# A change to a kernel

A Trainium2 kernel in Tile. Each change is traced through the code before it is run; then its result is given, and at the end why.

## The kernel

This version passes the check below.

~~~python
from contextlib import ExitStack
import concourse.bass as bass
import concourse.tile as tile
from concourse import mybir
from concourse._compat import with_exitstack
from concourse.masks import make_identity
F32 = mybir.dt.float32
F16 = mybir.dt.float16
BF16 = mybir.dt.bfloat16
I32 = mybir.dt.int32
AF = mybir.ActivationFunctionType
ALU = mybir.AluOpType
AX = mybir.AxisListType
NEG_SLOPE = 0.2
EPS_DEN = 1e-16
EPS_LN = 1e-5
NO_EDGE = -1e30
@with_exitstack
def kernel_body(
    ctx: ExitStack,
    tc: tile.TileContext,
    x: bass.AP,
    src: bass.AP,
    dst: bass.AP,
    w1: bass.AP,
    a_src1: bass.AP,
    a_dst1: bass.AP,
    b1: bass.AP,
    w2: bass.AP,
    a_src2: bass.AP,
    a_dst2: bass.AP,
    b2: bass.AP,
    out: bass.AP,
):
    nc = tc.nc
    P = 128
    N, D = x.shape
    H = a_src1.shape[0]
    E = src.shape[0]
    NT = N // P
    DC = D // P
    HALF = D // 2
    EC = E // P
    EH = EC // 2
    HK = DC // 2
    HN = N // 2
    L, R = slice(0, HALF), slice(HALF, D)
    assert N == NT * P and NT == 4 and D == DC * P and E == EC * P and EC == 2 * EH and EH <= P
    assert N <= 512 and HALF <= 512 and DC == 2 * HK
    const = ctx.enter_context(tc.tile_pool(name="const", bufs=1))
    keep = ctx.enter_context(tc.tile_pool(name="keep", bufs=1))
    wpool = ctx.enter_context(tc.tile_pool(name="weights", bufs=1))
    hpool = ctx.enter_context(tc.tile_pool(name="hpool", bufs=2))
    small = ctx.enter_context(tc.tile_pool(name="small", bufs=4))
    mm = ctx.enter_context(tc.tile_pool(name="mm", bufs=5, space=bass.MemoryType.PSUM))
    tr = ctx.enter_context(tc.tile_pool(name="tr", bufs=2, space=bass.MemoryType.PSUM))
    bc = ctx.enter_context(tc.tile_pool(name="bc", bufs=1, space=bass.MemoryType.PSUM))
    ctx.enter_context(tc.manual_schedule())
    def row_bcast(ap_row):
        return bass.AP(tensor=ap_row.tensor, offset=ap_row.offset, ap=[[0, P], [1, D]])
    idx_i = const.tile([EH, 2, 2, P], I32, name="idx_i")
    for j, v in enumerate((dst, src)):
        nc.sync.dma_start(idx_i[:, j], v.rearrange("(r c p) -> c r p", p=P, c=EH))
    def load_x():
        t_ = hpool.tile([P, NT, D], F32, name="hs")
        for t in range(NT):
            nc.sync.dma_start(t_[:, t, :], x[t * P:(t + 1) * P, :])
        return t_
    x_sb = load_x()
    W1, W2, A = {}, {}, {}
    def load_w(W, h, slot, block):
        W[h] = []
        for r in range(2):
            w = wpool.tile([P, HK, D], F32, name=f"{slot}{r}")
            for k in range(HK):
                nc.sync.dma_start(w[:, k, :], block(r * HK + k))
            W[h].append(w)
    def load_w1(h, slot="w1"):
        load_w(W1, h, slot, lambda k: w1[k * P:(k + 1) * P, h * D:(h + 1) * D])
    def load_w2(h):
        load_w(W2, h, "w2", lambda k: w2[h * D + k * P:h * D + (k + 1) * P, :])
    def load_a(h, a_s, a_d):
        A[h] = []
        for name, a in (("a_s", a_s), ("a_d", a_d)):
            v = wpool.tile([P, D], F32, name=name, bufs=2)
            nc.sync.dma_start(v, row_bcast(a))
            A[h].append(v)
    load_w1(0)
    b1_rows = const.tile([H * DC, P], F32, name="b1_rows")
    nc.sync.dma_start(b1_rows, b1.rearrange("(j p) -> j p", p=P))
    load_w1(1, "w2")
    load_a(0, a_src1[0], a_dst1[0])
    load_a(1, a_src1[1], a_dst1[1])
    b2_bc = const.tile([P, D], F32, name="b2_bc")
    nc.sync.dma_start(b2_bc, row_bcast(b2))
    nodes = const.tile([P, N], F16, name="nodes")
    nc.gpsimd.iota(nodes, pattern=[[1, N]], base=0, channel_multiplier=0,
                   allow_small_or_imprecise_dtypes=True)
    ident = const.tile([P, P], F32, name="ident")
    make_identity(nc, ident)
    eps_ln = const.tile([P, 1], F32, name="eps_ln")
    nc.vector.memset(eps_ln, EPS_LN)
    ones = const.tile([P, 1], F32, name="ones")
    nc.vector.memset(ones, 1.0)
    far = const.tile([P, 1], F32, name="far")
    nc.vector.memset(far, -NO_EDGE)
    idx_f = const.tile([EH, 2, 2, P], F32, name="idx_f")
    nc.vector.tensor_copy(idx_f, idx_i)
    idx = const.tile([P, 2, EC], F32, name="idx")
    psi = tr.tile([P, 512], F32, name="tr")
    for j in range(2):
        for r in range(2):
            nc.tensor.transpose(psi[:, (2 * j + r) * EH:(2 * j + r + 1) * EH], idx_f[:, j, r, :],
                                ident[:EH, :EH])
    nc.vector.tensor_copy(idx, psi[:, :2 * EC].rearrange("p (j c) -> p j c", j=2))
    B = 32
    W = 2 * B
    first = [min(max(round(((c + 0.5) * P * N / E) / B - 1), 0), N // B - 2) for c in range(EC)]
    base = const.tile([P, EC], F32, name="base")
    runs = []
    for c in range(EC):
        if not runs or first[c] != first[runs[-1][0]]:
            runs.append([c, c])
        runs[-1][1] = c + 1
    for lo, hi in runs:
        nc.gpsimd.memset(base[:, lo:hi], float(first[lo] * B))
    rel = const.tile([P, EC], F16, name="rel")
    nc.vector.tensor_tensor(rel, idx[:, 0, :], base, op=ALU.subtract)
    below = const.tile([P, EC], F16, name="below")
    nc.vector.tensor_scalar(below, rel, 0.0, None, op0=ALU.is_lt)
    stray = const.tile([P, 1], F32, name="stray")
    nc.vector.scalar_tensor_tensor(below, rel, float(W), below, op0=ALU.is_ge, op1=ALU.add,
                                   accum_out=stray)
    pst = tr.tile([P, 512], F32, name="tr")
    nc.tensor.matmul(pst[:1, :1], stray, ones, start=True, stop=True)
    flag = const.tile([1, 1], I32, name="flag")
    nc.vector.tensor_copy(flag, pst[:1, :1])
    cnt = keep.tile([P, NT, N], F32, name="cnt")
    absent = keep.tile([P, NT, N], BF16, name="absent")
    xT = keep.tile([P, DC, N], F32, name="xT")
    xS = keep.tile([P, 3, HK, HN], F32, name="xS")
    scr = keep.tile([P, D], BF16, name="scr")
    def left(aT, s):
        a11, a12 = aT[:, :HK, :HN], aT[:, HK:, :HN]
        a21, a22 = aT[:, :HK, HN:], aT[:, HK:, HN:]
        tt = nc.vector.tensor_tensor
        return dict(P1=a11, P2=a12, P3=s[:, 2], P4=a22, P5=s[:, 0], P6=s[:, 1], P7=a21), [
            lambda: tt(s[:, 0], a21, a22, op=ALU.add),
            lambda: tt(s[:, 1], s[:, 0], a11, op=ALU.subtract),
            lambda: tt(a21, a11, a21, op=ALU.subtract),
            lambda: tt(s[:, 2], a12, s[:, 1], op=ALU.subtract),
        ]
    def right(W_, slot):
        lo, hi = W_
        b11, b12, b21, b22 = lo[:, :, L], lo[:, :, R], hi[:, :, L], hi[:, :, R]
        t1, t2, t4 = (wpool.tile([P, HK, HALF], F32, name=f"{slot}t{j}") for j in (1, 2, 4))
        tt = nc.vector.tensor_tensor
        return dict(P1=b11, P2=b21, P3=b22, P4=t4, P5=t1, P6=t2, P7=b12), [
            lambda: tt(t1, b12, b11, op=ALU.subtract),
            lambda: tt(t2, b22, t1, op=ALU.subtract),
            lambda: tt(b12, b22, b12, op=ALU.subtract),
            lambda: tt(t4, b21, t2, op=ALU.subtract),
        ]
    def product(ps, A_, B_, p, i, start):
        for k in range(HK):
            nc.tensor.matmul(ps[:, :HALF], A_[p][:, k, i * P:(i + 1) * P], B_[p][:, k, :],
                             start=start and k == 0, stop=k == HK - 1, skip_group_check=True)
    HS, AL, BC = {}, {}, {}
    def new_alpha(h):
        AL[h] = (small.tile([P, NT], F32, name="al_s"), small.tile([P, NT], F32, name="al_d"))
    def logits(h, feats, t):
        for al, a, sign in zip(AL[h], A[h], (1.0, -1.0)):
            nc.vector.scalar_tensor_tensor(scr, feats[:, t, :], sign, a, op0=ALU.mult,
                                           op1=ALU.mult, accum_out=al[:, t:t + 1])
    def projection(h, XA, B_):
        HS[h] = hs = hpool.tile([P, NT, D], F32, name="hs")
        new_alpha(h)
        bank = {}
        add = nc.vector.tensor_tensor
        def pair(p, i, start, empty):
            def multiply():
                if start:
                    bank[i] = mm.tile([P, 512], F32, name="mm")
                product(bank[i], XA, B_, p, i, start)
            return multiply, lambda: empty(i, bank[i][:, :HALF])
        steps = [
            ("P1", True, lambda i, ps: nc.scalar.copy(hs[:, 2 + i, L], ps)),
            ("P2", False, lambda i, ps: nc.scalar.copy(hs[:, i, L], ps)),
            ("P6", True, lambda i, ps: add(hs[:, i, R], hs[:, 2 + i, L], ps, op=ALU.add)),
            ("P7", True, lambda i, ps: add(hs[:, 2 + i, R], hs[:, i, R], ps, op=ALU.add)),
            ("P4", False, lambda i, ps: add(hs[:, 2 + i, L], hs[:, i, R], ps, op=ALU.add)),
            ("P5", True, lambda i, ps: add(hs[:, 2 + i, R], hs[:, 2 + i, R], ps, op=ALU.add)),
            ("P3", False, lambda i, ps: add(hs[:, i, R], hs[:, i, R], ps, op=ALU.add)),
        ]
        return [pair(p, i, start, empty) for p, start, empty in steps for i in range(2)]
    def second(h, A_, B_):
        bank = {}
        def pair(p, i, start, acc, new):
            def multiply():
                if start:
                    bank[i] = mm.tile([P, 512], F32, name="mm")
                product(bank[i], A_, B_, p, i, start)
            def empty():
                a, ps = acc(i), bank[i][:, :HALF]
                if new and h == 0:
                    nc.vector.tensor_copy(a, ps)
                else:
                    nc.vector.tensor_tensor(a, a, ps, op=ALU.add)
            return multiply, empty
        steps = [
            ("P1", True, lambda i: u2[:, i, :], True),
            ("P2", False, lambda i: h2[:, i, L], True),
            ("P6", True, lambda i: u2[:, i, :], False),
            ("P7", True, lambda i: h2[:, 2 + i, R], True),
            ("P4", False, lambda i: h2[:, 2 + i, L], True),
            ("P5", True, lambda i: h2[:, 2 + i, R], False),
            ("P3", False, lambda i: h2[:, i, R], True),
        ]
        return [pair(p, i, *rest) for p, *rest in steps for i in range(2)]
    for k in range(DC):
        ps = tr.tile([P, 512], F32, name="tr")
        for t in range(NT):
            nc.tensor.transpose(ps[:, t * P:(t + 1) * P], x_sb[:, t, k * P:(k + 1) * P], ident)
        nc.scalar.copy(xT[:, k, :], ps[:, :N])
    b1T = const.tile([P, H * DC], F32, name="b1T")
    nb1T = const.tile([P, H * DC], F32, name="nb1T")
    psb = bc.tile([P, 512], F32, name="bc")
    nc.tensor.transpose(psb[:, :H * DC], b1_rows, ident[:H * DC, :H * DC])
    def counted(t, ps):
        nc.scalar.copy(cnt[:, t, :], ps[:, :N])
        nc.scalar.activation(absent[:, t, :], ps[:, :N], AF.Relu, bias=far, scale=NO_EDGE)
    def whole_projection(h):
        HS[h] = hs = hpool.tile([P, NT, D], F32, name="hs")
        new_alpha(h)
        bank = {}
        def step(t, cols, k):
            def multiply():
                if k == 0:
                    bank[t, cols.start] = mm.tile([P, 512], F32, name="mm")
                ps = bank[t, cols.start][:, :HALF]
                nc.tensor.matmul(ps, xT[:, k, t * P:(t + 1) * P], W1[h][k // HK][:, k % HK, cols],
                                 start=k == 0, stop=k == DC - 1)
                if k == DC - 1:
                    nc.scalar.copy(hs[:, t, cols], ps)
            return multiply
        return [step(t, cols, k) for t in (2, 3, 0, 1) for cols in (L, R) for k in range(DC)]
    with tc.tile_pool(name="onehot", bufs=4) as ohp:
        order = []
        for g in range(NT):
            rs = [list(range(lo, hi)) for lo, hi in runs if lo * NT // EC == g]
            while any(rs):
                order.append([r.pop(0) for r in rs if r])
        hits = {}
        for c in range(EC):
            for k in range(2):
                hits[first[c] + k] = hits.get(first[c] + k, 0) + 1
        todo = dict(hits)
        cps, done = {}, 0
        od = ohp.tile([P, EC, W], BF16, name="odw", bufs=1)
        def destinations(lo, hi):
            nc.vector.tensor_tensor(od[:, lo:hi, :],
                                    rel[:, lo:hi].unsqueeze(2).to_broadcast([P, hi - lo, W]),
                                    nodes[:, :W].unsqueeze(1).to_broadcast([P, hi - lo, W]),
                                    op=ALU.is_equal)
        def sources(wave):
            hot = {}
            for c in wave:
                hot[c] = ohp.tile([P, N], BF16, name="os", bufs=24)
                nc.vector.tensor_scalar(hot[c], nodes, idx[:, 1, c:c + 1], None, op0=ALU.is_equal)
            return hot
        def count(wave, hot):
            nonlocal done
            for k in range(2):
                for c in wave:
                    b = first[c] + k
                    t, r = b * B // P, b * B % P
                    if t not in cps:
                        cps[t] = tr.tile([P, 512], F32, name="tr")
                    nc.tensor.matmul(cps[t][r:r + B, :N], od[:, c, k * B:(k + 1) * B], hot[c],
                                     start=todo[b] == hits[b], stop=todo[b] == 1,
                                     tile_position=(0, r), skip_group_check=True)
                    todo[b] -= 1
            while done < NT and all(todo[b] == 0 for b in range(done * P // B, (done + 1) * P // B)):
                counted(done, cps[done])
                done += 1
        XA, xsums = left(xT, xS)
        B1, tsums = right(W1[1], "w2")
        steps = whole_projection(0)
        extra = {3: xsums[:1], 4: xsums[1:2], 8: tsums[:1], 10: tsums[1:2], 12: tsums[2:3], 14: tsums[3:],
                 16: [lambda: logits(0, HS[0], 2)], 23: [lambda: logits(0, HS[0], 3)],
                 25: xsums[2:3], 26: xsums[3:], 29: [lambda: logits(0, HS[0], 0)]}
        quarter = EC // NT
        destinations(0, quarter)
        destinations(quarter, 2 * quarter)
        pos = 0
        for w, wave in enumerate(order):
            if w in (4, 10):
                lo = (2 if w == 4 else 3) * quarter
                destinations(lo, lo + quarter)
            hot = sources(wave)
            if w == 6:
                again = nc.values_load(flag[:1, :1], min_val=0, max_val=E)
            for f in extra.pop(w, []):
                f()
            want = min(4 + (w + 1) * len(steps) // len(order), len(steps))
            while pos < want:
                steps[pos]()
                pos += 1
            count(wave, hot)
        assert not extra and pos == len(steps) and done == NT
        logits(0, HS[0], 1)
        nc.vector.tensor_copy(b1T, psb[:, :H * DC])
        nc.vector.tensor_scalar(nb1T, b1T, -1.0, None, op0=ALU.mult)
        with tc.If(again != 0):
            for t in range(NT):
                ps = mm.tile([P, 512], F32, name="mm")
                for c in range(EC):
                    o1 = ohp.tile([P, P], BF16, name="od")
                    o2 = ohp.tile([P, N], BF16, name="os", bufs=24)
                    nc.vector.tensor_scalar(o1, nodes[:, t * P:(t + 1) * P], idx[:, 0, c:c + 1], None,
                                            op0=ALU.is_equal)
                    nc.vector.tensor_scalar(o2, nodes, idx[:, 1, c:c + 1], None, op0=ALU.is_equal)
                    nc.tensor.matmul(ps[:, :N], o1, o2, start=c == 0, stop=c == EC - 1)
                counted(t, ps)
    late = ctx.enter_context(tc.tile_pool(name="late", bufs=1))
    h2 = late.tile([P, NT, D], F32, name="h2")
    u2 = late.tile([P, 2, HALF], F32, name="u2")
    gT = late.tile([P, DC, N], F32, name="gT")
    gS = late.tile([P, 3, HK, HN], F32, name="gS")
    PT = late.tile([P, NT, N], F32, name="PT")
    work = ctx.enter_context(tc.tile_pool(name="work", bufs=2))
    def spread(h):
        BC[h] = bc.tile([P, 512], F32, name="bc")
        for t in range(NT):
            nc.tensor.transpose(BC[h][:, t * P:(t + 1) * P],
                                AL[h][0][:, t:t + 1].to_broadcast([P, P]), ident)
    def scores(h, t):
        q = work.tile([P, N], F32, name="q", bufs=4)
        nc.scalar.activation(q, BC[h][:, :N], AF.Identity, bias=AL[h][1][:, t:t + 1], scale=-1.0)
        nc.vector.scalar_tensor_tensor(q, q, NEG_SLOPE, q, op0=ALU.mult, op1=ALU.min)
        nmax = small.tile([P, 1], F32, name="nmax")
        nc.vector.tensor_tensor_reduce(out=q, in0=q, in1=absent[:, t, :], scale=1.0, scalar=-NO_EDGE,
                                       op0=ALU.add, op1=ALU.min, accum_out=nmax)
        nc.scalar.activation(q, q, AF.Exp, bias=nmax, scale=-1.0)
        return q
    def weigh(q, t, scale=True):
        den = small.tile([P, 1], F32, name="den")
        nc.vector.scalar_tensor_tensor(q, q, 1.0, cnt[:, t, :], op0=ALU.mult, op1=ALU.mult,
                                       accum_out=den)
        rden = small.tile([P, 1], F32, name="rden")
        nc.vector.tensor_scalar(rden, den, EPS_DEN, None, op0=ALU.add)
        nc.vector.reciprocal(rden, rden)
        if scale:
            nc.vector.tensor_scalar(q, q, rden, None, op0=ALU.mult)
        return rden
    def turn(q, t):
        ps = tr.tile([P, 512], F32, name="tr")
        for s in range(NT):
            nc.tensor.transpose(ps[:, s * P:(s + 1) * P], q[:, s * P:(s + 1) * P], ident)
        nc.scalar.copy(PT[:, :, t * P:(t + 1) * P], ps[:, :N].rearrange("p (s d) -> p s d", d=P))
    def aggregate(h, c):
        ps = mm.tile([P, 512], F32, name="mm")
        for s in range(NT):
            nc.tensor.matmul(ps[:, :N], HS[h][:, s, c * P:(c + 1) * P], PT[:, s, :],
                             start=(s == 0), stop=(s == NT - 1))
        j = h * DC + c
        neg = work.tile([P, N], F32, name="neg")
        pos = work.tile([P, N], F32, name="pos")
        nc.scalar.activation(neg, ps[:, :N], AF.Relu, bias=nb1T[:, j:j + 1], scale=-1.0)
        nc.scalar.activation(pos, ps[:, :N], AF.Relu, bias=b1T[:, j:j + 1])
        nc.scalar.activation(neg, neg, AF.Exp, scale=-1.0)
        return lambda: nc.vector.scalar_tensor_tensor(gT[:, c, :], neg, -1.0, pos, op0=ALU.add, op1=ALU.add)
    pairs = projection(1, XA, B1)
    q = []
    for n, (multiply, empty) in enumerate(pairs):
        multiply()
        if n == 1:
            spread(0)
        if 2 <= n < 6:
            q.append(scores(0, n - 2))
        if 4 <= n < 8:
            weigh(q[n - 4], n - 4)
        empty()
        if n in (7, 9, 11, 13):
            turn(q[(n - 7) // 2], (n - 7) // 2)
        if n in (11, 13):
            logits(1, HS[1], 2 + (n - 11) // 2)
    load_w2(0)
    B2, pending = right(W2[0], "w2")
    for h in range(H):
        last = h == H - 1
        if h + 2 < H:
            load_w1(h + 2)
            load_a(h + 2, a_src1[h + 2], a_dst1[h + 2])
        elif h + 2 == H:
            load_a(H, a_src2[0], a_dst2[0])
            new_alpha(H)
        else:
            xr = load_x()
        GA, gsums = left(gT, gS)
        finish = []
        for c in range(DC):
            finish.append(aggregate(h, c))
            if c:
                finish.pop(0)()
            if not last and c in (0, 2):
                logits(h + 1, HS[h + 1], c // 2)
            if c > 1 and pending:
                pending.pop(0)()
        pairs = second(h, GA, B2)
        for m, _ in pairs[:2]:
            m()
        pairs[0][1]()
        finish.pop(0)()
        gsums[0]()
        gsums[1]()
        pairs[1][1]()
        if not last:
            spread(h + 1)
        pairs[2][0]()
        gsums[2]()
        pairs[3][0]()
        gsums[3]()
        pairs[2][1]()
        pairs[3][1]()
        q = []
        for n in range(2, 7):
            for m, _ in pairs[2 * n:2 * n + 2]:
                m()
            if not last:
                if n < 6:
                    q.append(scores(h + 1, n - 2))
                if n > 2:
                    weigh(q[n - 3], n - 3)
            for i, (_, e) in enumerate(pairs[2 * n:2 * n + 2]):
                e()
                if last and n >= 4:
                    c, u = ((h2[:, 2 + i, L], u2[:, i, :]), (h2[:, 2 + i, R], u2[:, i, :]),
                            (h2[:, i, R], u2[:, i, :]))[n - 4]
                    nc.vector.tensor_tensor(c, c, u, op=ALU.add)
                    if n > 4:
                        logits(H, h2, 2 + i if n == 5 else i)
        if last:
            break
        if h + 1 < H:
            load_w2(h + 1)
        if h + 2 < H:
            B_, sums = right(W1[h + 2], "w1")
            pairs = projection(h + 2, XA, B_)
            B2, sums2 = right(W2[h + 1], "w2")
            for n in range(14):
                pairs[n][0]()
                if n < 2:
                    sums[2 * n]()
                    sums[2 * n + 1]()
                pairs[n][1]()
                if n in (1, 3, 5, 7):
                    turn(q[n // 2], n // 2)
                if n in (8, 9, 10, 12):
                    sums2.pop(0)()
                if n in (11, 13):
                    logits(h + 2, HS[h + 2], 2 + (n - 11) // 2)
        else:
            for t in range(NT):
                turn(q[t], t)
            B2, sums2 = right(W2[h + 1], "w2")
            for f in sums2:
                f()
    for t in range(NT):
        nc.gpsimd.tensor_tensor(xr[:, t, :], xr[:, t, :], b2_bc, op=ALU.add)
    spread(H)
    y = hpool.tile([P, NT, D], F32, name="hs")
    mv = small.tile([P, NT, nc.vector.BN_AGGR_DIM], F32, name="mv")
    q = [scores(H, 0), scores(H, 1)]
    rden = [weigh(q[0], 0, scale=False)]
    for t in range(NT):
        turn(q[t], t)
        if t + 2 < NT:
            q.append(scores(H, t + 2))
        if t + 1 < NT:
            rden.append(weigh(q[t + 1], t + 1, scale=False))
        st = small.tile([P, 2, nc.vector.BN_STATS_DIM], F32, name="st")
        for g, cols in enumerate((L, R)):
            ps = mm.tile([P, 512], F32, name="mm")
            for s in range(NT):
                nc.tensor.matmul(ps[:, :HALF], PT[:, s, t * P:(t + 1) * P], h2[:, s, cols],
                                 start=(s == 0), stop=(s == NT - 1))
            nc.vector.scalar_tensor_tensor(y[:, t, cols], ps[:, :HALF], rden[t], xr[:, t, cols],
                                           op0=ALU.mult, op1=ALU.add)
            nc.vector.bn_stats(st[:, g, :], y[:, t, cols])
        nc.vector.bn_aggr(mv[:, t, :], st)
    rstd = small.tile([P, NT], F32, name="rstd")
    nc.scalar.activation(rstd, mv[:, :, 1], AF.Sqrt, bias=eps_ln)
    nc.vector.reciprocal(rstd, rstd)
    for t in range(NT):
        nc.vector.tensor_scalar(y[:, t, :], y[:, t, :], mv[:, t, 0:1], rstd[:, t:t + 1],
                                op0=ALU.subtract, op1=ALU.mult)
        nc.sync.dma_start(out[t * P:(t + 1) * P, :], y[:, t, :])
_INS = ['x', 'src', 'dst', 'L0_gnn_W1', 'L0_gnn_a_src1', 'L0_gnn_a_dst1', 'L0_gnn_b1',
        'L0_gnn_W2', 'L0_gnn_a_src2', 'L0_gnn_a_dst2', 'L0_gnn_b2']
_OUTS = [((512, 768), 'float32')]
def kernel(**inputs):
    import numpy as _np
    import concourse.bacc as _bacc
    import concourse.tile as _tile
    from concourse import mybir as _mybir
    from concourse.bass_utils import run_bass_kernel_spmd as _run
    nc = _bacc.Bacc("TRN2", target_bir_lowering=False, num_devices=1)
    arrays, args = {}, []
    for name in _INS:
        a = _np.ascontiguousarray(inputs[name])
        arrays[f"in_{name}_dram"] = a
        args.append(nc.dram_tensor(f"in_{name}_dram", a.shape, _mybir.dt.from_np(a.dtype), kind="ExternalInput").ap())
    for i, (shape, dtype) in enumerate(_OUTS):
        dt = _mybir.dt.from_np(_np.dtype(dtype))
        args.append(nc.dram_tensor(f"out_{i}_dram", shape, dt, kind="ExternalOutput").ap())
    with _tile.TileContext(nc) as tc:
        kernel_body(tc, *args)
    r = _run(nc, [arrays], core_ids=[0])
    got = tuple(r.results[0][f"out_{i}_dram"] for i in range(len(_OUTS)))
    return got[0]
~~~

## The check

Each version is built for the chip and then run in the instruction-level simulator with its race detector on. The run must end, and the outputs must be finite and agree with the reference within bounds. A version can fail by a data race, a semaphore race, a deadlock, NaN or inf, wrong values, a read of memory that it has not written, or a refusal by the build. The simulator fills memory that was never written with NaN and refuses most reads of bytes that still belong to an earlier tile. Tile gives a tile its slot at its first write; tiles of one tag take their slots in the order in which the code first writes them, while other ready work may be reordered; a deadlock over slots is found when the kernel is built.

## Change 1, to the kernel above

~~~diff
--- before.py
+++ after.py
@@ -66,7 +66,6 @@
         for t in range(NT):
             nc.sync.dma_start(t_[:, t, :], x[t * P:(t + 1) * P, :])
         return t_
-    x_sb = load_x()
     W1, W2, A = {}, {}, {}
     def load_w(W, h, slot, block):
         W[h] = []
@@ -85,7 +84,15 @@
             v = wpool.tile([P, D], F32, name=name, bufs=2)
             nc.sync.dma_start(v, row_bcast(a))
             A[h].append(v)
-    load_w1(0)
+    x_sb = hpool.tile([P, NT, D], F32, name="hs")
+    W1[0] = [wpool.tile([P, HK, D], F32, name=f"w1{r}") for r in range(2)]
+    for tiles, cols in (((2,), L), ((3,), R), ((0, 1), None)):
+        for t in tiles:
+            nc.scalar.dma_start(x_sb[:, t, :], x[t * P:(t + 1) * P, :])
+        if cols is not None:
+            for r in range(2):
+                nc.sync.dma_start(W1[0][r][:, :, cols],
+                                  w1[r * HK * P:(r + 1) * HK * P, cols].rearrange("(k p) d -> p k d", p=P))
     b1_rows = const.tile([H * DC, P], F32, name="b1_rows")
     nc.sync.dma_start(b1_rows, b1.rearrange("(j p) -> j p", p=P))
     load_w1(1, "w2")
@@ -217,15 +224,15 @@
             ("P3", False, lambda i: h2[:, i, R], True),
         ]
         return [pair(p, i, *rest) for p, *rest in steps for i in range(2)]
-    for k in range(DC):
-        ps = tr.tile([P, 512], F32, name="tr")
-        for t in range(NT):
-            nc.tensor.transpose(ps[:, t * P:(t + 1) * P], x_sb[:, t, k * P:(k + 1) * P], ident)
-        nc.scalar.copy(xT[:, k, :], ps[:, :N])
+    def turn_x(t):
+        for ks in (range(4), range(4, DC)):
+            ps = mm.tile([P, 512], F32, name="mm")
+            for j, k in enumerate(ks):
+                nc.tensor.transpose(ps[:, j * P:(j + 1) * P], x_sb[:, t, k * P:(k + 1) * P], ident)
+            nc.scalar.copy(xT[:, ks.start:ks.stop, t * P:(t + 1) * P],
+                           ps[:, :len(ks) * P].rearrange("p (k n) -> p k n", n=P))
     b1T = const.tile([P, H * DC], F32, name="b1T")
     nb1T = const.tile([P, H * DC], F32, name="nb1T")
-    psb = bc.tile([P, 512], F32, name="bc")
-    nc.tensor.transpose(psb[:, :H * DC], b1_rows, ident[:H * DC, :H * DC])
     def counted(t, ps):
         nc.scalar.copy(cnt[:, t, :], ps[:, :N])
         nc.scalar.activation(absent[:, t, :], ps[:, :N], AF.Relu, bias=far, scale=NO_EDGE)
@@ -233,17 +240,19 @@
         HS[h] = hs = hpool.tile([P, NT, D], F32, name="hs")
         new_alpha(h)
         bank = {}
-        def step(t, cols, k):
+        def step(t, cols, r):
             def multiply():
-                if k == 0:
+                if r == 0:
                     bank[t, cols.start] = mm.tile([P, 512], F32, name="mm")
                 ps = bank[t, cols.start][:, :HALF]
-                nc.tensor.matmul(ps, xT[:, k, t * P:(t + 1) * P], W1[h][k // HK][:, k % HK, cols],
-                                 start=k == 0, stop=k == DC - 1)
-                if k == DC - 1:
+                for k in range(HK):
+                    nc.tensor.matmul(ps, xT[:, r * HK + k, t * P:(t + 1) * P], W1[h][r][:, k, cols],
+                                     start=r == 0 and k == 0, stop=r == 1 and k == HK - 1)
+                if r == 1:
                     nc.scalar.copy(hs[:, t, cols], ps)
             return multiply
-        return [step(t, cols, k) for t in (2, 3, 0, 1) for cols in (L, R) for k in range(DC)]
+        groups = ((2, L), (3, L), (2, R), (3, R), (0, L), (0, R), (1, L), (1, R))
+        return [step(t, cols, r) for t, cols in groups for r in range(2)]
     with tc.tile_pool(name="onehot", bufs=4) as ohp:
         order = []
         for g in range(NT):
@@ -258,6 +267,7 @@
         cps, done = {}, 0
         od = ohp.tile([P, EC, W], BF16, name="odw", bufs=1)
         def destinations(lo, hi):
+            hi = min(hi, EC)
             nc.vector.tensor_tensor(od[:, lo:hi, :],
                                     rel[:, lo:hi].unsqueeze(2).to_broadcast([P, hi - lo, W]),
                                     nodes[:, :W].unsqueeze(1).to_broadcast([P, hi - lo, W]),
@@ -265,7 +275,7 @@
         def sources(wave):
             hot = {}
             for c in wave:
-                hot[c] = ohp.tile([P, N], BF16, name="os", bufs=24)
+                hot[c] = ohp.tile([P, N], BF16, name="os", bufs=36)
                 nc.vector.tensor_scalar(hot[c], nodes, idx[:, 1, c:c + 1], None, op0=ALU.is_equal)
             return hot
         def count(wave, hot):
@@ -285,38 +295,47 @@
                 done += 1
         XA, xsums = left(xT, xS)
         B1, tsums = right(W1[1], "w2")
-        steps = whole_projection(0)
-        extra = {3: xsums[:1], 4: xsums[1:2], 8: tsums[:1], 10: tsums[1:2], 12: tsums[2:3], 14: tsums[3:],
-                 16: [lambda: logits(0, HS[0], 2)], 23: [lambda: logits(0, HS[0], 3)],
-                 25: xsums[2:3], 26: xsums[3:], 29: [lambda: logits(0, HS[0], 0)]}
-        quarter = EC // NT
-        destinations(0, quarter)
-        destinations(quarter, 2 * quarter)
-        pos = 0
-        for w, wave in enumerate(order):
-            if w in (4, 10):
-                lo = (2 if w == 4 else 3) * quarter
-                destinations(lo, lo + quarter)
-            hot = sources(wave)
-            if w == 6:
+        items = whole_projection(0)
+        turns = {0: 2, 2: 3, 6: 0, 10: 1}
+        wholes = len(items)
+        extra = {2: xsums[:1], 3: tsums[:2], 4: [*tsums[2:], lambda: logits(0, HS[0], 2)],
+                 5: [xsums[1], lambda: logits(0, HS[0], 3)], 6: [*xsums[2:], lambda: logits(0, HS[0], 0)]}
+        BW = 4
+        batches = [order[i:i + BW] for i in range(0, len(order), BW)]
+        pos, ready, quarter = 0, 0, EC // NT
+        for n, batch in enumerate(batches):
+            while ready <= max(c for wave in batch for c in wave):
+                destinations(ready, ready + quarter)
+                ready += quarter
+            hot = [sources(wave) for wave in batch]
+            for f in extra.pop(n, []):
+                f()
+            want = min(2 + ((n + 1) * (wholes + 4) * BW + len(order) - 1) // len(order), wholes + 4)
+            while pos < want:
+                if pos == wholes:
+                    pairs = projection(1, XA, B1)
+                    items += [lambda p=p: (p[0](), p[1]()) for p in pairs[:4]]
+                if pos in turns:
+                    turn_x(turns[pos])
+                items[pos]()
+                pos += 1
+            if n == 2:
+                psb = mm.tile([P, 512], F32, name="mm")
+                nc.tensor.transpose(psb[:, :H * DC], b1_rows, ident[:H * DC, :H * DC])
+                nc.scalar.copy(b1T, psb[:, :H * DC])
+                nc.scalar.activation(nb1T, psb[:, :H * DC], AF.Copy, scale=-1.0)
+            if n == 1:
                 again = nc.values_load(flag[:1, :1], min_val=0, max_val=E)
-            for f in extra.pop(w, []):
-                f()
-            want = min(4 + (w + 1) * len(steps) // len(order), len(steps))
-            while pos < want:
-                steps[pos]()
-                pos += 1
-            count(wave, hot)
-        assert not extra and pos == len(steps) and done == NT
+            for wave, h_ in zip(batch, hot):
+                count(wave, h_)
+        assert not extra and pos == len(items) and done == NT
         logits(0, HS[0], 1)
-        nc.vector.tensor_copy(b1T, psb[:, :H * DC])
-        nc.vector.tensor_scalar(nb1T, b1T, -1.0, None, op0=ALU.mult)
         with tc.If(again != 0):
             for t in range(NT):
                 ps = mm.tile([P, 512], F32, name="mm")
                 for c in range(EC):
                     o1 = ohp.tile([P, P], BF16, name="od")
-                    o2 = ohp.tile([P, N], BF16, name="os", bufs=24)
+                    o2 = ohp.tile([P, N], BF16, name="os", bufs=36)
                     nc.vector.tensor_scalar(o1, nodes[:, t * P:(t + 1) * P], idx[:, 0, c:c + 1], None,
                                             op0=ALU.is_equal)
                     nc.vector.tensor_scalar(o2, nodes, idx[:, 1, c:c + 1], None, op0=ALU.is_equal)
@@ -335,8 +354,12 @@
             nc.tensor.transpose(BC[h][:, t * P:(t + 1) * P],
                                 AL[h][0][:, t:t + 1].to_broadcast([P, P]), ident)
     def scores(h, t):
+        return rank(lift(h, t), t)
+    def lift(h, t):
         q = work.tile([P, N], F32, name="q", bufs=4)
         nc.scalar.activation(q, BC[h][:, :N], AF.Identity, bias=AL[h][1][:, t:t + 1], scale=-1.0)
+        return q
+    def rank(q, t):
         nc.vector.scalar_tensor_tensor(q, q, NEG_SLOPE, q, op0=ALU.mult, op1=ALU.min)
         nmax = small.tile([P, 1], F32, name="nmax")
         nc.vector.tensor_tensor_reduce(out=q, in0=q, in1=absent[:, t, :], scale=1.0, scalar=-NO_EDGE,
@@ -370,21 +393,23 @@
         nc.scalar.activation(pos, ps[:, :N], AF.Relu, bias=b1T[:, j:j + 1])
         nc.scalar.activation(neg, neg, AF.Exp, scale=-1.0)
         return lambda: nc.vector.scalar_tensor_tensor(gT[:, c, :], neg, -1.0, pos, op0=ALU.add, op1=ALU.add)
-    pairs = projection(1, XA, B1)
-    q = []
-    for n, (multiply, empty) in enumerate(pairs):
-        multiply()
-        if n == 1:
-            spread(0)
-        if 2 <= n < 6:
-            q.append(scores(0, n - 2))
-        if 4 <= n < 8:
-            weigh(q[n - 4], n - 4)
-        empty()
-        if n in (7, 9, 11, 13):
-            turn(q[(n - 7) // 2], (n - 7) // 2)
-        if n in (11, 13):
-            logits(1, HS[1], 2 + (n - 11) // 2)
+    pairs[4][0]()
+    spread(0)
+    q = [lift(0, t) for t in range(NT)]
+    for n in range(5, 14):
+        pairs[n][0]()
+        if n == 5:
+            for t in range(NT):
+                rank(q[t], t)
+        elif n < 10:
+            weigh(q[n - 6], n - 6)
+        pairs[n - 1][1]()
+        if n in (7, 9, 10, 11):
+            t = (n - 7) // 2 if n < 10 else n - 8
+            turn(q[t], t)
+        if n > 11:
+            logits(1, HS[1], n - 10)
+    pairs[13][1]()
     load_w2(0)
     B2, pending = right(W2[0], "w2")
     for h in range(H):
~~~

### Trace

1. The diff, in order.
 - `x_sb` loses `load_x()`. Tiles 2, 3, 0, 1 now load on the ScalarE DMA queue, into tag `hs`.
 - `load_w1(0)` becomes four column-half DMAs on `nc.sync` into tags `w10`, `w11`.
 - `turn_x(t)` replaces the `xT` loop: `mm` banks instead of `tr`, one node tile per call.
 - `psb` moves from `bc` to `mm`, and ScalarE evacuates it.
 - `whole_projection` becomes 16 items in a new group order.
 - `destinations` clamps `hi`; `os` goes from 24 to 36 slots.
 - The counting loop works in batches of four waves, and four pairs of `projection(1, ...)` move into it.
 - `scores` is split into `lift` and `rank`; the remaining pairs 4..13 run with each empty one step late.

2. Sizes. `out` gives N=512, D=768, so NT=4, DC=6, HK=3, HALF=384, HN=256. E is not printed. The passing code bounds the wave count L. `assert not extra` with key 29 needs L >= 30. `logits(0, HS[0], 0)` at w=29 needs 4 + 29*48//L >= 36, so L <= 43. EC=96 gives runs 9, 6 (x13), 9 and L=9+6+6+9=30; EC=128 gives 12+8+8+12=40. The checks below use the whole range 30..43.

3. Loads. Is every byte of `W1[0]` and `x_sb` written? cols=L comes with tile 2 and cols=R with tile 3, for r=0 and 1. The source is `w1[r * HK * P:(r + 1) * HK * P, cols]` as "(k p) d -> p k d", which is [128, 3, 384] and matches `W1[0][r][:, :, cols]`. Head 0 owns columns 0..767, so L and R are its halves. Tiles 0 and 1 come in the third tuple. The partition is dim 0 on the SBUF side and the last dim is contiguous. The Trainium skill's DMA page allows plain HWDGE copies from both SP and ACT. All the bytes are covered.

4. `turn_x`. The first bank holds k=0..3 (4*128=512 columns), the second k=4,5 (256). The copy goes to `xT[:, ks.start:ks.stop, t * P:(t + 1) * P]`, shape [128, len, 128], equal to the rearranged source. Each tile fits one 2 KiB bank and is emptied before the next is used. TensorE writes PSUM and ScalarE reads it, both legal.

5. Is `xT` there before each item? Items 0,1 are (2,L); 2,3 (3,L); 4,5 (2,R); 6,7 (3,R); 8..11 tile 0; 12..15 tile 1. `turns = {0: 2, 2: 3, 6: 0, 10: 1}` puts tile 2 before item 0, tile 3 before 2, tile 0 before 6 and tile 1 before 10. Each comes first. Inside an item the start flag falls only at r=0, k=0 and the stop at r=1, k=2, with r=0 and r=1 adjacent, so one bank is open at a time.

6. The sums, one of which overwrites `xT`. `tt(a21, a11, a21, ...)` destroys tiles 2 and 3 for k<3, so it must follow item 6; `xsums[1]` needs tiles 0 and 1. Extras run before their batch's items. With `want` = 2+ceil(80(n+1)/L):
 - L=43: pos is 4, 6, 8, 10, 12, 14 after n=0..5. L=40: 4, 6, 8, 10, 12, 14. L=30: 5, 8, 10, 13, 16, 18.
 - n=2, `xsums[:1]`: pos >= 6, and tiles 2 and 3 were turned by pos 2.
 - n=4, logits of tile 2: pos >= 10, needs 6. n=5, logits of tile 3: pos >= 12, needs 8.
 - n=5, `xsums[1]`: item 10 has run, so tile 1 is turned.
 - n=6, `xsums[2:]`: pos >= 14, past item 6; logits of tile 0 needs 12.
 The order is right across the range. `tsums` overwrite b12 only, while pairs 0..3 use b11 and b21.

7. Does the loop end complete? L >= 30 gives at least 8 batches, so keys up to 6 are popped. In the last batch 4(n+1) >= L, so want=20. At pos 16 `projection` extends `items` to 20, and `p=p` binds each pair. The assertion holds.

8. One-hot slots. A batch holds at most 16 `os` tiles (four runs per group, four waves) against 36 slots. Their readers, the batch's `count` calls, come before the next batch's first write, so no write waits on a reader traced after it. `while ready <= max(...)` fills `od` through each c before `count` reads it. `count` keeps the old wave order, so `tr` opens t=0..3 as before; psi and pst are done first.

9. Space. `os` grows 12 KiB. At EC=128 `onehot` is 1024+36864+16384=54272 bytes. It closes before `late` and `work`, which take 45056+16384=61440 on the same base. The larger footprint already fits; EC=136 would give 55296.

10. Tag `hs`, two slots: `x_sb`, `HS[0]`, then `HS[1]`, first written at item 16. The last reader of `x_sb` is `turn_x(1)` at item 10. Not circular. The `mm` tag has five slots: pairs 0 and 1 hold two until items 18 and 19, and nothing else there stays open. The tiles inside `tc.If` find all earlier ones finished.

11. `psb`: transpose [H*DC, 128] to [128, H*DC], then `nc.scalar.copy` and `activation(..., AF.Copy, scale=-1.0)`. The Trainium skill's ScalarE page gives func(scale*in+bias), so `nb1T` is -b1T. Both come before `aggregate`. `flag` is written before the loop, and `values_load` at n=1 precedes the If.

12. The late empties. `lambda: empty(i, bank[i][:, :HALF])` looks up `bank` when called; can `pairs[n][0]()` replace the bank that `pairs[n - 1][1]()` will read? Adjacent pairs differ in i: at n=6 `bank[0]` is replaced while pair 5 reads `bank[1]`. P4 accumulates on P7's bank at n=8, after P7 i=0 was emptied at n=7; P3 at n=12 follows P5's empty at n=11. Empties 4..12 run in order and 13 after the loop, so the `hs` recurrence is intact and no partial sum is read late.

13. Scores. Four `lift`s fill the four `q` slots after `spread(0)`, which needs all four logits of head 0; the last, tile 1, comes before the If. All ranks run at n=5, weigh t at n=6..9, turns at 7, 9, 10, 11: each turn follows its weigh. `logits(1, HS[1], 2)` at n=12 needs pair 10's empty (n=11); t=3 at n=13 needs pair 11's (n=12). Tiles 0 and 1 wait for the head loop, after pair 13. `rank` still ends in `return q`, so later `scores` calls are unchanged.

14. Nothing open was found. The riskiest new access is the in-place a21 write against the reordered whole projection; key 6 with pos >= 14 closes it. The next is the late `bank[i]` lookup, closed by the alternation of i. The unprinted E is confined by the passing schedule. The forecast is a pass.

Verdict before the run: it passes the check (chance of passing: 88 in 100).

### Result

The version passed the check. It also gave the right result on a Trainium2 chip.

## Why change 1 passed

A near version deadlocked:

~~~text
DeadlockException: Deadlock detected!
Tile tr_599 (needed by I-600, InstMatmult from kernel.py::231) is waiting for a slot of tag 'tr' (without tag= or offset=, a tile's tag is its name) of pool 'tr' (bufs=2); all of that tag's slots are held by tr_260, tr_468.
If the tiles on a line above must be live at the same time, raise bufs= for their tag or give some of them another tag.
  line 540, in kernel: with _tile.TileContext(nc) as tc:
~~~

From that version to this one:

~~~diff
--- before.py
+++ after.py
@@ -227,5 +227,5 @@
     def turn_x(t):
         for ks in (range(4), range(4, DC)):
-            ps = tr.tile([P, 512], F32, name="tr")
+            ps = mm.tile([P, 512], F32, name="mm")
             for j, k in enumerate(ks):
                 nc.tensor.transpose(ps[:, j * P:(j + 1) * P], x_sb[:, t, k * P:(k + 1) * P], ident)
@@ -297,9 +297,8 @@
         B1, tsums = right(W1[1], "w2")
         items = whole_projection(0)
-        pairs = projection(1, XA, B1)
-        turns = {0: 2, 2: 3, 8: 0, 12: 1}
-        items += [lambda p=p: (p[0](), p[1]()) for p in pairs[:4]]
-        extra = {2: xsums[:2], 3: tsums[:2], 4: [*tsums[2:], lambda: logits(0, HS[0], 2)],
-                 5: [lambda: logits(0, HS[0], 3)], 6: [*xsums[2:], lambda: logits(0, HS[0], 0)]}
+        turns = {0: 2, 2: 3, 6: 0, 10: 1}
+        wholes = len(items)
+        extra = {2: xsums[:1], 3: tsums[:2], 4: [*tsums[2:], lambda: logits(0, HS[0], 2)],
+                 5: [xsums[1], lambda: logits(0, HS[0], 3)], 6: [*xsums[2:], lambda: logits(0, HS[0], 0)]}
         BW = 4
         batches = [order[i:i + BW] for i in range(0, len(order), BW)]
@@ -312,6 +311,9 @@
             for f in extra.pop(n, []):
                 f()
-            want = min(2 + ((n + 1) * len(items) * BW + len(order) - 1) // len(order), len(items))
+            want = min(2 + ((n + 1) * (wholes + 4) * BW + len(order) - 1) // len(order), wholes + 4)
             while pos < want:
+                if pos == wholes:
+                    pairs = projection(1, XA, B1)
+                    items += [lambda p=p: (p[0](), p[1]()) for p in pairs[:4]]
                 if pos in turns:
                     turn_x(turns[pos])
~~~

The most fragile point is slot pressure on tag `tr`, which has bufs=2 in the kernel. `count` keeps a bank in `cps[t]` over several batches, until every 32-row block of that node tile is counted. A wave hits blocks `first[c] + k` for k in 0, 1, so the run with `first` = 3 opens `cps[1]` (block 4) before `cps[0]` is finished. At such times both `tr` slots are taken, and only later `count` calls release them.

`turn_x` now runs between those calls, so it must not ask for `tr`. The line that keeps it right is `ps = mm.tile([P, 512], F32, name="mm")`: `mm` has five slots, and its banks there are emptied without waiting for a later `count`.

The near version had `tr.tile(...)` in that place. Its message says tr_599, needed by matmult I-600, waits while tr_260 and tr_468 hold both slots. The source line named fits the transpose in `turn_x`. The holders are likely two `cps` banks; the message does not name them. Deciding rule, from the message: a tile waits for a slot while all of its tag's slots are held. The build stopped, so that version gave no program.

The near version also put `xsums[:2]` at key 2, where `xsums[1]` reads a11 before tiles 0 and 1 are turned (`8: 0, 12: 1`); not run. Here `xsums[1]` stands at key 5.

The trace in hindsight. The forecast was right. Step 6 closed the ordering of the sums, which the near version had wrong. Step 10 counted the `mm` slots, and step 8 noted the `tr` order. No step asked what would happen if `turn_x` drew on `tr` while two `cps` banks were open, and step 14 ranked other accesses as riskiest, so the main risk was passed only indirectly, through "`mm` banks instead of `tr`". Steps 2, 6 and 9 rested on a range for the unprinted E. The result settles the open doubts about order and space for the E that was run; the chip run gave the right result too.

To carry over. When PSUM work is moved in among steps that keep banks of a tag open across iterations, count how many of that tag's slots are held at that point and whether their release comes later in the code than the new request.
